# A change to a kernel

A Trainium2 kernel in raw Bass. Each change is traced through the code before it is run; then its result is given, and at the end why.

## The inputs

The reference program's inputs, by name, type and shape:

~~~text
L0_attn_x: float32 [8, 256, 128]
L0_attn_Wz: float32 [128, 128]
L0_attn_bz: float32 [128]
L0_attn_Wh: float32 [128, 128]
L0_attn_bh: float32 [128]
L0_ffn_Wqkv: float32 [6, 128, 3072]
L0_ffn_q_scale: float32 [6, 64]
L0_ffn_k_scale: float32 [6, 64]
L0_ffn_Wo: float32 [6, 1024, 128]
L0_ffn_ln_g: float32 [6, 128]
L0_ffn_ln_b: float32 [6, 128]
L0_ffn_W1: float32 [6, 128, 682]
L0_ffn_b1: float32 [6, 682]
L0_ffn_W2: float32 [6, 341, 128]
L0_ffn_b2: float32 [6, 128]
L1_attn_Wqa: float32 [128, 64]
L1_attn_Wqb: float32 [64, 128]
L1_attn_Wkva: float32 [128, 32]
L1_attn_Wkvb: float32 [32, 64]
L1_attn_Wout: float32 [128, 128]
L1_attn_bout: float32 [128]
L1_ffn_W1: float32 [8, 128, 512]
L1_ffn_b1: float32 [8, 512]
L1_ffn_W2: float32 [8, 512, 128]
L1_ffn_b2: float32 [8, 128]
L1_ffn_Wg: float32 [128, 8]
L1_ffn_bg: float32 [8]
~~~

## The kernel

This version passes the check below. Parts that the changes do not touch are left out, as marked.

~~~python
import math
from contextlib import ExitStack
import numpy as np
import concourse.bass as bass
from concourse import mybir
from concourse.bass import ds
F32 = mybir.dt.float32
BF16 = mybir.dt.bfloat16
I32 = mybir.dt.int32
U32 = mybir.dt.uint32
ALU = mybir.AluOpType
ACT = mybir.ActivationFunctionType
AX = mybir.AxisListType
P = 128
D = 128
NB, SEQ = 8, 256
NT = SEQ // P
DEPTH = 6
HEADS, DH = 16, 64
INNER = HEADS * DH
WIN = 32
# ... lines 22 to 25 left out
UPB = NT * 2
FF = int(D * 4 * 2 / 3)
FC = math.ceil(FF / P)
FSZ = [min(P, FF - P * c) for c in range(FC)]
# ... lines 30 to 32 left out
EC = DFF // P
# ... lines 34 to 40 left out
NR_STEPS = 11
WL_STEPS = NR_STEPS + 3
LN_STEPS = NR_STEPS + 4
CONST_COLS = {}
_at = 0
for _name, _n in (("ident", P), ("rot", NT * 4 * DH), ("rope", 2 * SEQ), ("rowmask", GRP), ("zsel", P), ("iota", NE),
# ... lines 47 to 50 left out
class Signal:
    def __init__(self, sem, per=1, credit=0):
        self.sem, self.per, self.credit = sem, per, credit
    def after(self, n, k=None):
        return (n + self.credit) * self.per + (self.per if k is None else k) if self.per > 1 else n + self.credit + 1
    def start(self, eng):
        if self.credit:
            eng.sem_inc(self.sem, self.credit * self.per)
def steps(eng, count, lag):
    for s in range(lag):
        yield s, (lambda d, s=s: s >= d)
    with eng.Fori(lag, count) as s:
        yield s, (lambda d: True)
    for s in range(count, count + lag):
        yield s, (lambda d, s=s: s - d < count)
def mixed_kernel(nc, A, out):
    with ExitStack() as ctx:
        def sb(name, shape, dt=F32):
            return ctx.enter_context(nc.sbuf_tensor(name, shape, dt))
        def sig(name, per=1, credit=0):
            return Signal(ctx.enter_context(nc.semaphore(name)), per, credit)
        bank = [ctx.enter_context(nc.psum_tensor(f"bank{i}", [P, 512], F32)) for i in range(8)]
# ... lines 73 to 76 left out
        ident = cst("ident")
# ... lines 78 to 85 left out
        lnin = sb("lnin", [P, SEQ])
        lns = sb("lns", [P, SEQ])
        lnk = sb("lnk", [P, NT, P])
        lnx = sb("lnx", [P, NT, P])
        lnst = sb("lnst", [P, NT, 6])
        lnmv = sb("lnmv", [P, NT, 2])
# ... lines 92 to 98 stand in the diff
        wo = sb("wo", [P, HEADS // 2, D])
        qks = sb("qks", [P, 4, DH])
        rot = sb("rot_t", [P, NT, 4, DH])
# ... lines 102 to 107 left out
        sc8 = sb("sc8", [P, UPB, HH])
# ... lines 109 to 115 left out
        vS = sb("vS", [P, UPB, 2, HP, DH])
# ... lines 117 to 125 left out
        w1 = sb("w1", [P, 2 * FF])
        w2 = sb("w2", [P, FC, D])
        lngb = sb("lngb", [P, 2])
        b1c = sb("b1c", [P, 2, FC])
        b2c = sb("b2c", [P, 1])
        gs = sb("gs", [P, FC, SEQ])
        hT = sb("hT", [P, 2, FC, SEQ])
# ... lines 133 to 147 left out
        cpT = [vS[:, i].rearrange("p e q d -> p (e q d)") for i in range(UPB)] + [t1[:, i].rearrange("p h d -> p (h d)") for i in range(2)]
# ... lines 149 to 170 left out
        eh = wqkv[:, 0:2 * EC * SEQ].rearrange("p (m c k) -> p m c k", m=2, c=EC)
# ... lines 172 to 180 left out
        ln_in = sig("ln_in", credit=1)
        ln_t1 = sig("ln_t1", credit=1)
        ln_tok = sig("ln_tok", credit=1)
        ln_stats = sig("ln_stats", credit=1)
        ln_chain = sig("ln_chain", per=NR_STEPS + 3)
        ln_t2 = sig("ln_t2", credit=1)
        ln_out = sig("ln_out", credit=1)
# ... lines 188 to 194 left out
        q_mm, k_mm, v_mm = (sig(x, credit=1) for x in ("q_mm", "k_mm", "v_mm"))
# ... lines 196 to 198 left out
        q_sq, k_sq, v_ev = (sig(x, credit=2) for x in ("q_sq", "k_sq", "v_ev"))
# ... lines 200 to 203 left out
        nr_chain = sig("nr_chain", per=NR_STEPS, credit=2)
        sc_done = sig("sc_done", credit=2)
        u_res = sig("u_res", credit=6)
# ... lines 207 to 213 stand in the diff
        add_u = sig("add_u")
        cswap, cvones = sig("cswap"), sig("cvones")
        lat_mm, lat_ev, c_pq, c_pk, c_pv = (sig(x, credit=2) for x in ("lat_mm", "lat_ev", "c_pq", "c_pk", "c_pv"))
# ... lines 217 to 228 left out
        credited = {
            "pe": (ln_t1, ln_t2, q_mm, k_mm, v_mm, qt_mm, kt_mm, s_mm, pt_mm, o_mm, ot_mm, y_mm, h_mm, f_mm,
                   lat_mm, c_pq, c_pk, c_pv, c_s, c_pt, c_o, c_z, c_y, e_down),
            "act": (ln_out, ln_tok, q_sq, k_sq, v_ev, qt_ev, kt_ev, p_exp, pt_ev, ot_ev, g_act,
                    cv_ev, lat_ev, c_oev, c_exp, c_ptev, e_gelu),
            "dve": (ln_in, ln_stats, q_mul, k_mul, s_max, s_nb, p_sum, p_inv, o_norm,
                    ss_red, nr_chain, sc_done, u_res, h_mul, f_res,
# ... lines 236 to 239 left out
        LA_LOADS, LF_LOADS = 8, 10
        LN_F, LN_C = 0, DEPTH * NB
        def hold(eng):
            eng.sem_inc(held.sem, 1)
        def col(t, a):
            return t[:, a:a + 1]
        def wide_turn(pe, w, g, src, bank_):
            for t in range(TG):
                mm = pe.transpose(bank_[:, t * P:(t + 1) * P], src(g * TG + t), ident)
            mm.then_inc(w_turn.sem, 1)
        def wide_stats(dve, tok, g):
            for t in range(g * TG, (g + 1) * TG):
                ins = dve.bn_stats(wst[:, t, :], tok[:, t, :])
            return ins
        def wide_normalise(dve, w, tok):
# ... lines 255 to 259 left out
            dve.tensor_scalar(wve[:, :], wmv[:, :, 1], EPS, None, ALU.add).then_inc(w_chain.sem, 1)
            rsqrt(dve, wy[:, :], wve[:, :], wt[:, :], w_chain, w, 3)
            dve.wait_ge(w_chain.sem, w_chain.after(w))
            for g in range(NGR):
                for t in range(g * TG, (g + 1) * TG):
                    ins = dve.tensor_scalar(wnorm[:, t, :], tok[:, t, :], wmv[:, t, 0:1], wy[:, t:t + 1], ALU.subtract, ALU.mult)
                ins.then_inc(w_norm.sem, 1)
        def wide_back(pe, w, g, bank_):
            pe.wait_ge(w_norm.sem, w_norm.after(NGR * w + g))
            for t in range(TG):
                mm = pe.transpose(bank_[:, t * P:(t + 1) * P], wnorm[:, g * TG + t, :], ident)
            mm.then_inc(w_back.sem, 1)
# ... lines 272 to 289 stand in the diff
                mm = pe.transpose(dst[:, t * P:(t + 1) * P], lnx[:, t, :], ident)
            mm.then_inc(ln_t2.sem, 1)
        def rsqrt(dve, y, v, tmp, chain, n, first, lo=0, hi=NR_STEPS):
            for k in range(lo, hi):
# ... lines 294 to 297 left out
                elif k == 1:
                    ins = dve.tensor_scalar(y.bitcast(I32), tmp.bitcast(I32), -1.0, MAGIC, ALU.mult, ALU.add)
                elif k % 3 == 2:
                    ins = dve.tensor_tensor(tmp, y, y, ALU.mult)
                elif k % 3 == 0:
                    ins = dve.scalar_tensor_tensor(out=tmp, in0=tmp, scalar=-0.5, in1=v, op0=ALU.mult, op1=ALU.mult)
                else:
# ... lines 305 to 316 stand in the diff
                    hold(dve)
                    for t in range(NT):
                        ins = dve.bn_aggr(lnmv[:, t, :], lnst[:, t, :])
                    ins.then_inc(ln_chain.sem, 1)
                elif k == 2:
                    dve.wait_ge(ln_chain.sem, ln_chain.after(i, 2))
                    dve.tensor_scalar(lnve[:, :], lnmv[:, :, 1], EPS, None, ALU.add).then_inc(ln_chain.sem, 1)
                elif k < 3 + NR_STEPS:
                    rsqrt(dve, lny[:, :], lnve[:, :], lnt[:, :], ln_chain, i, 3, k - 3, k - 2)
# ... lines 326 to 332 stand in the diff
                    ins.then_inc(ln_stats.sem, 1)
        def seq_cols(b, n=SEQ, off=0):
            return ds(b * SEQ + off, n) if not isinstance(b, int) else slice(b * SEQ + off, b * SEQ + off + n)
        def shifted_copy(dve, dst, b):
            h = D // 2
# ... lines 338 to 345 stand in the diff
                    yield bs, B, j, (lambda d, j=j, live=live: live((d - j + UPB - 1) // UPB)), (lambda d, n0=n0, j=j: n0 + j - d)
        def attention_pe(pe, layer):
            for bs, B, j, live, unit in units(pe, layer):
                if live(0):
                    n, h, t = unit(0), j // NT, j % NT
                    if j == 0:
                        pe.wait_ge(xs_in.sem, xs_in.after(layer * (NB + 1) + bs))
                    xt = xs[:, t * P:(t + 1) * P]
                    pe.wait_ge(q_sq.sem, q_sq.after(n - 1))
                    pe.matmul(bank[0][:, :], xt, wqkv[:, h * 512:(h + 1) * 512], start=True, stop=True).then_inc(q_mm.sem, 1)
# ... lines 356 to 368 stand in the diff
                    pe.wait_ge(pt_ev.sem, pt_ev.after(n - 1))
                    for p in range(HP):
                        mm = pe.transpose(bank[6][:, p * P:(p + 1) * P],
                                          pr[:, (j - L_P) % 2, 2 * p:2 * p + 2, :].rearrange("q h k -> q (h k)"), ident)
                    mm.then_inc(pt_mm.sem, 1)
                if live(L_O):
                    n = unit(L_O)
                    pe.wait_ge(o_norm.sem, o_norm.after(n))
                    if live(L_S):
                        pe.wait_ge(kt_ev.sem, kt_ev.after(unit(L_S)))
                    else:
                        pe.wait_ge(ot_ev.sem, ot_ev.after(n - 1))
                    for p in range(HP):
# ... lines 382 to 387 stand in the diff
                    pe.wait_ge(qt_ev.sem, qt_ev.after(n))
                    pe.wait_ge(kt_ev.sem, kt_ev.after(n))
                    pe.wait_ge(p_exp.sem, p_exp.after(n - 1))
# ... lines 391 to 398 left out
                if live(L_T):
                    n, par = unit(L_T), (j - L_T) % 2
                    pe.wait_ge(q_add.sem, q_add.after(n))
                    pe.wait_ge(qt_ev.sem, qt_ev.after(n - 1))
                    for p in range(HP):
                        mm = pe.transpose(bank[3][:, p * P:(p + 1) * P], qr[:, par, p * P:(p + 1) * P], ident)
                    mm.then_inc(qt_mm.sem, 1)
                if live(L_P):
                    n = unit(L_P)
                    jj = (j - L_P) % UPB
                    h, t = jj // NT, jj % NT
                    pe.wait_ge(pt_ev.sem, pt_ev.after(n))
                    pe.wait_ge(v_dma[jj].sem, v_dma[jj].after(B if j >= L_P else B - 1))
# ... lines 412 to 418 left out
                if live(L_T):
                    n, par = unit(L_T), (j - L_T) % 2
                    pe.wait_ge(k_norm.sem, k_norm.after(n))
                    pe.wait_ge(ot_ev.sem, ot_ev.after(n - 3))
                    for p in range(HP):
                        mm = pe.transpose(bank[4][:, p * P:(p + 1) * P],
                                          kr[:, par, 2 * p:2 * p + 2, :].rearrange("q h k -> q (h k)"), ident)
                    mm.then_inc(kt_mm.sem, 1)
                if live(L_O):
                    n, jj = unit(L_O), (j - L_O) % UPB
                    h, t = jj // NT, jj % NT
# ... lines 430 to 435 stand in the diff
                    mm.then_inc(y_mm.sem, 1)
        def attention_act(act, layer):
            for bs, B, j, live, unit in units(act, layer):
                if live(0):
                    n = unit(0)
                    act.wait_ge(k_mm.sem, k_mm.after(n))
                    act.wait_ge(sq_half.sem, sq_half.after(n - 1))
# ... lines 443 to 448 stand in the diff
                                   bank[2][:, :].rearrange("p (q e d) -> p q e d", e=2, d=DH), ACT.Copy).then_inc(v_ev.sem, 1)
                if live(L_P):
                    n = unit(L_P)
                    act.wait_ge(pt_mm.sem, pt_mm.after(n))
                    act.wait_ge(o_mm.sem, o_mm.after(n - 1))
                    act.activation(pT[:, :, :].rearrange("p a b -> p (a b)"), bank[6][:, :], ACT.Copy).then_inc(pt_ev.sem, 1)
                if live(L_O):
                    n = unit(L_O)
                    jj = (j - L_O) % UPB
                    h, t = jj // NT, jj % NT
                    act.wait_ge(ot_mm.sem, ot_mm.after(n))
                    act.activation(attT[:, h * HP:(h + 1) * HP, t * P:(t + 1) * P],
                                   bank[4][:, :].rearrange("p (a b) -> p a b", a=HP), ACT.Copy).then_inc(ot_ev.sem, 1)
                if live(L_S):
                    n = unit(L_S)
# ... lines 464 to 467 left out
                    for hd in range(HH):
                        ins = act.activation(pr[:, par, hd, :], bank[5][:, hd * 64:(hd + 1) * 64], ACT.Exp,
                                             scale=sc8[:, (j - L_S) % UPB, hd:hd + 1], bias=nbias[:, par, hd:hd + 1])
                    ins.then_inc(p_exp.sem, 1)
                if live(L_T):
                    n = unit(L_T)
                    jj = (j - L_T) % UPB
                    h, t = jj // NT, jj % NT
                    act.wait_ge(qt_mm.sem, qt_mm.after(n))
                    act.activation(qT[:, :, :].rearrange("p a b -> p (a b)"), bank[3][:, :], ACT.Copy).then_inc(qt_ev.sem, 1)
                    act.wait_ge(kt_mm.sem, kt_mm.after(n))
                    for e in range(2):
                        ins = act.activation(kBD[64 * e:64 * e + 64, h, :, e, WIN + t * P:WIN + (t + 1) * P],
                                             bank[4][64 * e:64 * e + 64, :].rearrange("p (a b) -> p a b", a=HP), ACT.Copy)
                    ins.then_inc(kt_ev.sem, 1)
        def attention_dve(dve, layer):
            dve.wait_ge(tabs.sem, layer + 1)
            for bs, B, j, live, unit in units(dve, layer):
                if j == 0 and isinstance(bs, int) and bs == 0:
                    dve.wait_ge(f_res.sem, f_res.after(B - 1))
                    dve.wait_ge(v_mm.sem, v_mm.after(unit(0) - 1))
                    shifted_copy(dve, xs, 0).then_inc(xs_in.sem, 1)
                def factors(lag, lo, hi):
                    if live(lag):
                        if lo == 0:
                            n = unit(lag)
                            dve.wait_ge(ss_red.sem, ss_red.after(n, 2))
# ... lines 495 to 500 stand in the diff
                        n = unit(0)
                        src = bank[m][:, :].rearrange("p (h d) -> p h d", d=DH)
                        swp = bank[m][:, :].rearrange("p (h s d) -> p h s d", h=HH, s=2)[:, :, ::-1, :]
                        tab = rot[:, t, 2 * m:2 * m + 2, :]
                        dve.wait_ge(mm.sem, mm.after(n))
                        dve.wait_ge(add.sem, add.after(n - 1))
                        dve.tensor_tensor(t1[:, m], src, tab[:, 0, :].unsqueeze(1).broadcast_to([P, HH, DH]), ALU.mult)
                    factors(L_T, 4 + 2 * m, 5 + 2 * m)
                    if live(0):
                        dve.tensor_tensor(t2[:, m].rearrange("p h (s d) -> p h s d", s=2), swp,
                                          tab[:, 1, :].rearrange("p (s d) -> p s d", s=2).unsqueeze(1).broadcast_to([P, HH, 2, DH // 2]),
                                          ALU.mult).then_inc(mul.sem, 1)
                    factors(L_T, 5 + 2 * m, 6 + 2 * m)
                if live(L_P):
# ... lines 515 to 525 stand in the diff
                    dve.wait_ge(s_mm.sem, s_mm.after(n))
                    dve.tensor_reduce(mx[:, par, :], bank[5][:, :].rearrange("p (h k) -> p h k", h=HH), AX.X, ALU.max).then_inc(s_max.sem, 1)
                if live(L_S):
                    dve.wait_ge(s_max.sem, s_max.after(n))
                    dve.wait_ge(sc_done.sem, sc_done.after(n))
# ... lines 531 to 552 stand in the diff
                    dve.wait_ge(p_inv.sem, p_inv.after(n))
# ... lines 554 to 560 stand in the diff
                    dve.wait_ge(y_mm.sem, y_mm.after(n))
                    dve.wait_ge(u_res.sem, u_res.after(n - NT))
                    dve.tensor_tensor(u, u, bank[2][:, 0:P], ALU.add).then_inc(u_res.sem, 1)
        def attention_pool(pool, layer):
            pool.wait_ge(ld_wa.sem, (layer + 1) * 16 * LA_LOADS)
            pool.wait_ge(k_mul.sem, k_mul.after(layer * NB * UPB - 1))
            for t in range(NT):
                ins = pool.tensor_tensor(rot[:, t], rot_base[:, t], qks[:, :, :], ALU.mult)
            ins.then_inc(tabs.sem, 1)
            for bs, B, j, live, unit in units(pool, layer):
                if live(0):
                    n, par = unit(0), j % 2
                    pool.wait_ge(q_mul.sem, q_mul.after(n))
                    pool.wait_ge(qt_mm.sem, qt_mm.after(n - 2))
                    pool.tensor_tensor(qr[:, par, :].rearrange("p (h d) -> p h d", h=HH), t1[:, 0], t2[:, 0], ALU.add).then_inc(q_add.sem, 1)
# ... lines 576 to 578 left out
                    pool.tensor_tensor(sqh[:, :, :], sq[:, :, 0:DH // 2], sq[:, :, DH // 2:], ALU.add).then_inc(sq_half.sem, 1)
                if live(L_T):
                    n, par = unit(L_T), (j - L_T) % 2
# ... lines 582 to 584 left out
                    pool.tensor_tensor(kr[:, par], kr0[:, :, :], rn[:, HH:].unsqueeze(2).broadcast_to([P, HH, DH]),
                                       ALU.mult).then_inc(k_norm.sem, 1)
                if live(0):
                    n = unit(0)
                    pool.wait_ge(k_mul.sem, k_mul.after(n))
                    pool.wait_ge(k_norm.sem, k_norm.after(n - 1))
                    pool.tensor_tensor(kr0[:, :, :], t1[:, 1], t2[:, 1], ALU.add).then_inc(k_add.sem, 1)
        def value_moves(h, t, j):
            for e in range(2):
                base = 64 * e
                for w in range(t * NWT, (t + 1) * NWT + 1):
                    lo = w * WIN - WIN
                    a, b = max(lo, t * P), min(lo + 2 * WIN, (t + 1) * P)
                    if w < NW and a < b:
                        yield (vBD[base + a - lo:base + b - lo, h, w, e, :, :], vS[a - t * P:b - t * P, j, e, :, :])
        def attention_sp(sp, layer):
            with sp.Fori(0, NB) as b:
                B = layer * NB + b
                for j in range(UPB):
                    n = B * UPB + j
                    sp.wait_ge(v_ev.sem, v_ev.after(n))
                    hold(sp)
                    sp.wait_ge(o_mm.sem, o_mm.after(n - 3))
                    for dst, src in value_moves(j // NT, j % NT, j):
                        sp.dma_start(dst, src).then_inc(v_dma[j].sem, 16)
        def gated_cols(s, c):
            if isinstance(s, int):
                return hT[0:FSZ[c], s % 2, c, :]
# ... lines 613 to 688 stand in the diff
            def row(name):
                return A[name][ds(layer, 1)]
            half = DH // 2
            sp.wait_ge(y_mm.sem, y_mm.after(layer * NB * UPB - 1))
# ... lines 693 to 698 left out
            sp.dma_start(wqkv[:, :], row("L0_ffn_Wqkv").rearrange("l p n -> (l p) n")).then_inc(ld_wa.sem, 16)
            sp.dma_start(wo[:, :, :], row("L0_ffn_Wo").rearrange("l (c p) n -> p (l c) n", p=P)).then_inc(ld_wa.sem, 16)
            sp.wait_ge(f_res.sem, f_res.after(layer * NB - 1))
            hold(sp)
            full = (FC - 1) * P
            sp.dma_start(w1[:, :], row("L0_ffn_W1").rearrange("l p n -> (l p) n")).then_inc(ld_wf.sem, 16)
            v = row("L0_ffn_W2")
            sp.dma_start(w2[:, 0:FC - 1, :], v[:, 0:full, :].rearrange("l (c p) n -> p (l c) n", p=P)).then_inc(ld_wf.sem, 16)
            sp.dma_start(w2[0:FF - full, FC - 1, :], v[:, full:FF, :].rearrange("l p n -> (l p) n")).then_inc(ld_wf.sem, 16)
            v = row("L0_ffn_b1")
            for m in range(2):
                o = m * FF
                sp.dma_start(b1c[:, m, 0:FC - 1], v[:, o:o + full].rearrange("l (c p) -> p (l c)", p=P), allow_slow_non_contiguous=True).then_inc(ld_wf.sem, 16)
                sp.dma_start(b1c[0:FF - full, m, FC - 1:FC], v[:, o + full:o + FF].rearrange("l p -> p l"), allow_slow_non_contiguous=True).then_inc(ld_wf.sem, 16)
            for m, name in enumerate(("L0_ffn_ln_g", "L0_ffn_ln_b")):
                sp.dma_start(lngb[:, m:m + 1], row(name).rearrange("l p -> p l"), allow_slow_non_contiguous=True).then_inc(ld_wf.sem, 16)
            sp.dma_start(b2c[:, 0:1], row("L0_ffn_b2").rearrange("l p -> p l"), allow_slow_non_contiguous=True).then_inc(ld_wf.sem, 16)
        def tail_loads(sp):
            def load(dst, src, **how):
                sp.dma_start(dst, src, **how).then_inc(ld_tail.sem, 16)
# ... lines 719 to 743 left out
        def gru_pe(pe):
            pe.wait_ge(ld_const.sem, 16)
            pe.wait_ge(ld_x.sem, 16)
            for g in range(NGR):
                for t in range(TG):
                    mm = pe.transpose(bank[g][:, t * P:(t + 1) * P], xtok[:, TG * g + t, :], ident)
# ... lines 750 to 772 left out
        def gru_act(act):
# ... lines 774 to 777 left out
            def keep(g):
                act.wait_ge(w_turn.sem, w_turn.after(g))
                act.activation(xtok[:, g * TG:(g + 1) * TG, :].rearrange("p t d -> p (t d)"), bank[4 + g][:, :],
                               ACT.Copy).then_inc(w_keep.sem, 1)
            for g in range(NGR):
# ... lines 783 to 785 left out
                act.activation(zs, bank[2 * (g % 2)][:, :], ACT.Sigmoid, bias=bzh[:, 0:1]).then_inc(z_sig.sem, 1)
# ... lines 787 to 792 left out
        def gru_dve(dve):
# ... lines 794 to 803 left out
            def scan(g):
# ... lines 805 to 807 left out
                dve.tensor_scalar(za, zs, -1.0, 1.0, ALU.mult, ALU.add).then_inc(gru_a.sem, 1)
                dve.scalar_tensor_tensor(out=zb, in0=bank[2 * (g % 2) + 1][:, :], scalar=bzh[:, 1:2], in1=zs,
                                         op0=ALU.add, op1=ALU.mult).then_inc(gru_b.sem, 1)
# ... lines 811 to 814 left out
                for q in range(GW // SEQ):
                    c = slice(q * SEQ, (q + 1) * SEQ)
                    ins = dve.tensor_tensor_scan(hs[:, c], za[:, c], zb[:, c], 0.0, ALU.mult, ALU.add)
# ... lines 818 to 820 left out
                dve.tensor_tensor(x, x, hs, ALU.add).then_inc(gru_res.sem, 1)
# ... lines 822 to 842 left out
        def lat_pe(pe):
# ... lines 844 to 846 left out
            pe.wait_ge(f_res.sem, f_res.after(DEPTH * NB - 1))
            low, high = bank[0][:, 0:SEQ], bank[0][:, SEQ:2 * SEQ]
            for s, live in steps(pe, NB, 2):
                for g in range(NG):
# ... lines 851 to 867 left out
                    if ok:
# ... lines 869 to 871 left out
                        for q in range(4):
                            mm = pe.transpose(bank[3][:, q * P:(q + 1) * P], cp[:, k % 3, q * P:(q + 1) * P], ident)
# ... lines 874 to 912 left out
                        for t in range(NT):
                            mm = pe.matmul(bank[2][:, t * 32:(t + 1) * 32], ckva[:, t * P:(t + 1) * P], wvb[:, :], start=True, stop=True)
                        mm.then_inc(c_pv.sem, 1)
# ... lines 916 to 922 stand in the diff
                            pe.wait_ge(ln_out.sem, ln_out.after(LN_C + s))
                            pe.matmul(low[0:QL, :], wqa[:, :], xnT[:, :], start=True, stop=True)
                            pe.matmul(high[0:KVL, :], wkva[:, :], xnT[:, :], start=True, stop=True).then_inc(lat_mm.sem, 1)
# ... lines 926 to 935 left out
        def lat_act(act):
            act.preload_act_table(ACT.Exp)
            for s, live in steps(act, NB, 2):
                for g in range(NG):
                    ok, lag, k = lagged(g, G_T, live)
                    if ok:
# ... lines 942 to 945 left out
                        act.activation(cpT[k % NTB], bank[3][:, :], ACT.Copy).then_inc(c_ptev.sem, 1)
                    if live(1):
# ... lines 948 to 952 left out
                        for hh in range(nh):
                            ins = act.activation(cp[:, g % 3, hh * n:(hh + 1) * n], bank[5 + g % 3][:, hh * n:(hh + 1) * n],
                                                 ACT.Exp, scale=QD ** -0.5, bias=cnb[:, g % 3, hh:hh + 1])
                        ins.then_inc(c_exp.sem, 1)
                    for t, slot in ((0, 7), (1, 3)):
                        c, ok = (s - 1, live(1)) if t == 0 else (s - 2, live(2))
                        if g == slot and ok:
                            act.wait_ge(c_o.sem, c_o.after(3 * c + 2 * t))
# ... lines 961 to 968 stand in the diff
                            act.activation(xnT[:, :], bank[0][:, SEQ:2 * SEQ], ACT.Copy).then_inc(ln_out.sem, 1)
                        if g == 7:
                            act.wait_ge(lat_mm.sem, lat_mm.after(s))
                            act.wait_ge(c_pq.sem, c_pq.after(s - 1))
                            act.wait_ge(c_pv.sem, c_pv.after(s - 1))
                            act.activation(cqa[:, :], bank[0][0:QL, 0:SEQ], ACT.Copy)
                            act.activation(ckva[:, :], bank[0][0:KVL, SEQ:2 * SEQ], ACT.Copy).then_inc(lat_ev.sem, 1)
                    if live(1) and g == 3:
# ... lines 977 to 979 left out
                        act.activation(cvn[:, :, :, :].rearrange("p t r d -> p (t r d)"), bank[2][:, 0:NT * KVH * QD],
                                       ACT.Copy).then_inc(cv_ev.sem, 1)
        def lat_dve(dve):
            dve.wait_ge(f_res.sem, f_res.after(DEPTH * NB - 1))
            dve.tensor_tensor(xT[:, :], xT[:, :], uT[:, 0:NB * SEQ], ALU.add).then_inc(add_u.sem, 1)
            dve.wait_ge(add_u.sem, 1)
            dve.wait_ge(ld_tail.sem, 16 * TAIL_LOADS)
            for s, live in steps(dve, NB, 2):
                for g in range(NG):
                    if live(0) and g == 0:
                        dve.wait_ge(ln_t1.sem, ln_t1.after(LN_C + s - 1))
                        dve.tensor_copy(lnin[:, :], xT[:, seq_cols(s)]).then_inc(ln_in.sem, 1)
                    i = LN_C + s
                    norm = live(0) and 1 <= g <= 5
# ... lines 994 to 1000 left out
                    if norm:
                        ln_normalise(dve, i, 3 * g - 3, 3 * g - 2)
                    if live(1):
                        dve.wait_ge(c_max.sem, c_max.after(G))
                        dve.wait_ge(c_exp.sem, c_exp.after(G - 3))
                        dve.tensor_scalar(cnb[:, g % 3, 0:nh], cmx[:, 0:nh], -(QD ** -0.5), None, ALU.mult).then_inc(c_nb.sem, 1)
                    if norm:
                        ln_normalise(dve, i, 3 * g - 2, 3 * g)
# ... lines 1009 to 1014 left out
                    for t, slot in ((0, 1), (1, 9)):
                        c = s - 2
                        if g == slot and live(2):
                            dve.wait_ge(c_z.sem, c_z.after(2 * c + t))
                            dve.wait_ge(c_y.sem, c_y.after(c - 1))
                            dve.tensor_tensor(con[:, t, :], cos_[:, t, :], bank[2][:, :], ALU.mult).then_inc(c_nrm.sem, 1)
                    if g == 11 and live(2):
                        c = s - 2
                        dve.wait_ge(c_y.sem, c_y.after(c))
                        dve.scalar_tensor_tensor(out=xT[:, seq_cols(c)], in0=bank[2][:, 0:SEQ], scalar=boutc[:, 0:1],
                                                 in1=xT[:, seq_cols(c)], op0=ALU.add, op1=ALU.add).then_inc(c_res.sem, 1)
                    if live(0):
                        if g == 8:
                            dve.wait_ge(c_pk.sem, c_pk.after(s))
                            dve.wait_ge(c_ck.sem, c_ck.after(s - 1))
                            dve.tensor_tensor(ct[:, 1, :], bank[0][:, :], rope, ALU.mult).then_inc(c_mk.sem, 1)
                        if g == 9:
                            dve.wait_ge(c_pq.sem, c_pq.after(s))
                            dve.wait_ge(c_cq.sem, c_cq.after(s - 1))
                            dve.tensor_tensor(ct[:, 0, :], bank[0][:, :], rope, ALU.mult).then_inc(c_mq.sem, 1)
        def lat_pool(pool):
            pool.wait_ge(add_u.sem, 1)
            def prepare(s):
                def mask_keys(j, k0, k1):
                    pool.tensor_tensor(ckm[:, j:j + 2, k0:k1], ck[:, k0:k1].unsqueeze(1).broadcast_to([P, 2, k1 - k0]),
                                       cst("rowmask")[:, j:j + 2].unsqueeze(2).broadcast_to([P, 2, k1 - k0]),
                                       ALU.mult).then_inc(c_ckm.sem, 1)
                pool.wait_ge(c_mk.sem, c_mk.after(s))
                pool.tensor_tensor(ck[:, :], ct[:, 1, 0:SEQ], ct[:, 1, SEQ:], ALU.add).then_inc(c_ck.sem, 1)
# ... lines 1044 to 1046 left out
                pool.tensor_tensor(cq[:, 0:P], ct[:, 0, 0:P], ct[:, 0, SEQ:SEQ + P], ALU.add)
# ... lines 1048 to 1051 left out
                pool.tensor_tensor(cq[:, P:SEQ], ct[:, 0, P:SEQ], ct[:, 0, SEQ + P:], ALU.add).then_inc(c_cq.sem, 1)
# ... lines 1053 to 1059 left out
            with pool.Fori(1, NB) as s:
# ... lines 1061 to 1063 left out
        def lat_sp(sp):
# ... lines 1065 to 1068 left out
            with sp.Fori(0, NB) as c:
# ... lines 1070 to 1080 left out
        def gate_pe(pe):
# ... lines 1082 to 1093 left out
            for g in range(NGR):
                for t in range(TG):
                    mm = pe.transpose(bank[4 + g][0:NE, t * P:(t + 1) * P], wA[:, g * TG + t, :], ident)
# ... lines 1097 to 1103 left out
        def gate_act(act):
            for g in range(NGR):
                act.wait_ge(w_turn.sem, w_turn.after(NGR + g))
                act.activation(acc[:, g * GW:(g + 1) * GW], bank[g][:, :], ACT.Copy).then_inc(w_keep.sem, 1)
# ... lines 1108 to 1111 left out
            for g in range(NGR):
                act.wait_ge(d_wT.sem, d_wT.after(g))
                act.activation(dwT[:, g * GW:(g + 1) * GW], bank[4 + g][0:NE, :], ACT.Copy).then_inc(d_wTev.sem, 1)
        GATE_STEPS = 11
        def gate_dve(dve):
# ... lines 1117 to 1153 left out
            for g in range(NGR):
                a = acc[:, g * GW:(g + 1) * GW]
                dve.wait_ge(d_b2.sem, d_b2.after(g))
                dve.tensor_tensor(a, a, bank[g][:, :], ALU.add).then_inc(d_acc.sem, 1)
# ... lines 1158 to 1182 left out
        def experts_act(act):
            act.preload_act_table(ACT.Gelu)
            for s, e, first, second, n in expert_slots(act):
                if first:
                    act.wait_ge(e_down.sem, e_down.after(n - 2))
                    for hb in range(2):
                        act.wait_ge(e_up.sem, e_up.after(2 * n + hb))
                        for c in range(2):
                            ch = 2 * hb + c
                            ins = act.activation(eh[:, e % 2, ch, :], bank[2 * (e % 2) + hb][:, c * SEQ:(c + 1) * SEQ], ACT.Gelu,
                                                 bias=b1e[:, e * EC + ch:e * EC + ch + 1])
# ... lines 1194 to 1213 left out
        def _(sp):
# ... lines 1215 to 1226 left out
            sp.wait_ge(y_mm.sem, y_mm.after(DEPTH * NB * UPB - 1))
# ... lines 1228 to 1230 left out
            with sp.Fori(0, NB) as b:
                sp.wait_ge(e_acc.sem, e_acc.after(NE * b + NE - 1))
                hold(sp)
                sp.dma_start(out[ds(b, 1)].rearrange("b (t p) d -> p (b t) d", p=P),
                             acc[:, seq_cols(b)].rearrange("p (t d) -> p t d", t=NT)).then_inc(st_out.sem, 16)
            sp.wait_ge(st_out.sem, 16 * NB)
        @block.gpsimd
        def _(pool):
# ... lines 1239 to 1246 left out
            pool.tensor_copy(identb[:, :], ident).then_inc(cast_done.sem, 1)
# ... lines 1248 to 1298 left out
def constants():
# ... lines 1300 to 1307 left out
    tok = np.arange(SEQ, dtype=f32)
# ... lines 1309 to 1311 left out
    scale = base[None, :] ** power[:, None]
# ... lines 1313 to 1356 left out
~~~

## The check

Each version is built for the chip and then run in the instruction-level simulator with its race detector on. The run must end, and the outputs must be finite and agree with the reference within bounds. A version can fail by a data race, a semaphore race, a deadlock, NaN or inf, wrong values, a read of memory that it has not written, or a refusal by the build. The simulator fills memory that was never written with NaN and refuses most reads of bytes that still belong to an earlier tile.

## Change 1, to the kernel above

~~~diff
--- before.py
+++ after.py
@@ -92,7 +92,8 @@
         lnve = sb("lnve", [P, NT])
         lny = sb("lny", [P, NT])
         lnt = sb("lnt", [P, NT])
-        xnT = sb("xnT", [P, SEQ])
+        xnF = sb("xnF", [P, NB * SEQ])
+        xnT = xnF[:, 0:SEQ]
         wzh = sb("wzh", [P, 2, D])
         bzh = sb("bzh", [P, 2])
         wqkv = sb("wqkv", [P, 3 * INNER])
@@ -207,7 +208,6 @@
         sq_half, q_add, k_add, k_norm = (sig(x, credit=2) for x in ("sq_half", "q_add", "k_add", "k_norm"))
         v_dma = [sig(f"v_dma{j}", per=16 * (10 if j % NT == 0 else 8), credit=1) for j in range(UPB)]
         ld_wf = sig("ld_wf")
-        f_in = sig("f_in")
         h_mm, f_mm = sig("h_mm", per=FC, credit=2), sig("f_mm", credit=3)
         g_act, h_mul = sig("g_act", per=FC, credit=1), sig("h_mul", per=FC, credit=2)
         f_res = sig("f_res", credit=NB)
@@ -272,18 +272,17 @@
         def wide_out(act, w, g, bank_, dst):
             act.wait_ge(w_back.sem, w_back.after(NGR * w + g))
             act.activation(dst[:, g * GW:(g + 1) * GW], bank_[:, :], ACT.Copy).then_inc(w_out.sem, 1)
-        def ln_turn_in(pe, i, src, filled):
-            pe.wait_ge(filled[0].sem, filled[0].after(filled[1]))
+        def ln_turn_in(pe, i, src, dst):
+            pe.wait_ge(ln_in.sem, ln_in.after(i))
             pe.wait_ge(ln_tok.sem, ln_tok.after(i - 1))
             for t in range(NT):
-                mm = pe.transpose(bank[0][:, t * P:(t + 1) * P], src[:, t * P:(t + 1) * P], ident)
+                mm = pe.transpose(dst[:, t * P:(t + 1) * P], src[:, t * P:(t + 1) * P], ident)
             mm.then_inc(ln_t1.sem, 1)
-        def ln_keep(act, i):
-            act.wait_ge(ln_chain.sem, ln_chain.after(i, 1))
+        def ln_keep(act, i, src):
+            act.wait_ge(ln_t1.sem, ln_t1.after(i))
             act.wait_ge(ln_stats.sem, ln_stats.after(i - 1))
-            act.activation(lnk[:, :, :].rearrange("p t d -> p (t d)"), bank[0][:, 0:SEQ], ACT.Copy).then_inc(ln_tok.sem, 1)
-        def ln_turn_out(pe, i, dst=None):
-            dst = bank[1][:, 0:SEQ] if dst is None else dst
+            act.activation(lnk[:, :, :].rearrange("p t d -> p (t d)"), src, ACT.Copy).then_inc(ln_tok.sem, 1)
+        def ln_turn_out(pe, i, dst):
             pe.wait_ge(ln_stats.sem, ln_stats.after(i))
             pe.wait_ge(ln_out.sem, ln_out.after(i - 1))
             for t in range(NT):
@@ -305,12 +304,11 @@
                     ins = dve.scalar_tensor_tensor(out=y, in0=tmp, scalar=1.5, in1=y, op0=ALU.add, op1=ALU.mult)
                 ins.then_inc(chain.sem, 1)
         def ln_normalise(dve, i, lo=0, hi=LN_STEPS):
-            tok = bank[0][:, 0:NT * P].rearrange("p (t d) -> p t d", t=NT)
             for k in range(lo, hi):
                 if k == 0:
-                    dve.wait_ge(ln_t1.sem, ln_t1.after(i))
+                    dve.wait_ge(ln_tok.sem, ln_tok.after(i))
                     for t in range(NT):
-                        ins = dve.bn_stats(lnst[:, t, :], tok[:, t, :])
+                        ins = dve.bn_stats(lnst[:, t, :], lnk[:, t, :])
                     ins.then_inc(ln_chain.sem, 1)
                 elif k == 1:
                     dve.wait_ge(ln_chain.sem, ln_chain.after(i, 1))
@@ -326,7 +324,6 @@
                 else:
                     dve.wait_ge(ln_chain.sem, ln_chain.after(i))
                     dve.wait_ge(ln_t2.sem, ln_t2.after(i - 1))
-                    dve.wait_ge(ln_tok.sem, ln_tok.after(i))
                     for t in range(NT):
                         ins = dve.tensor_scalar(lnx[:, t, :], lnk[:, t, :], lnmv[:, t, 0:1], lny[:, t:t + 1],
                                                 ALU.subtract, ALU.mult)
@@ -338,8 +335,9 @@
             dve.tensor_copy(dst[0:h, :], uT[0:h, seq_cols(b)])
             return dve.tensor_copy(dst[h:D, 1:SEQ], uT[h:D, seq_cols(b, SEQ - 1)])
         L_T, L_S, L_P, L_O = 1, 2, 3, 4
+        L_N = UPB + 1
         def units(eng, layer):
-            for bs, live in steps(eng, NB, 1):
+            for bs, live in steps(eng, NB, 2):
                 B = layer * NB + bs
                 n0 = B * UPB
                 for j in range(UPB):
@@ -356,13 +354,14 @@
                     pe.wait_ge(k_mul.sem, k_mul.after(n - 1))
                     pe.matmul(bank[1][:, :], xt, wqkv[:, INNER + h * 512:INNER + (h + 1) * 512],
                               start=True, stop=True).then_inc(k_mm.sem, 1)
-                    pe.wait_ge(v_ev.sem, v_ev.after(n - 1))
-                    pe.wait_ge(u_res.sem, u_res.after(n - L_O - 1))
-                    if j == 0:
-                        if isinstance(bs, int) and bs == 0:
-                            pe.wait_ge(f_res.sem, f_res.after(B - 1))
-                    pe.matmul(bank[2][:, :], xt, wqkv[:, 2 * INNER + h * 512:2 * INNER + (h + 1) * 512],
-                              start=True, stop=True).then_inc(v_mm.sem, 1)
+                if live(L_N + j) and j in (1, 3):
+                    i = LN_F + B - 2
+                    pe.wait_ge(v_ev.sem, v_ev.after(unit(1)))
+                    pe.wait_ge(u_res.sem, u_res.after(unit(L_O + 1)))
+                    if j == 1:
+                        ln_turn_in(pe, i, lns, bank[2][:, 0:SEQ])
+                    else:
+                        ln_turn_out(pe, i, bank[2][:, 0:SEQ])
                 if live(L_P):
                     n = unit(L_P)
                     pe.wait_ge(p_exp.sem, p_exp.after(n))
@@ -382,6 +381,18 @@
                         mm = pe.transpose(bank[4][:, p * P:(p + 1) * P],
                                           ob[:, (j - L_O) % 2, 2 * p:2 * p + 2, :].rearrange("q h k -> q (h k)"), ident)
                     mm.then_inc(ot_mm.sem, 1)
+                if live(0):
+                    n = unit(0)
+                    pe.wait_ge(v_ev.sem, v_ev.after(n - 1))
+                    pe.wait_ge(u_res.sem, u_res.after(n - L_O - 1))
+                    if j == 0:
+                        if isinstance(bs, int) and bs == 0:
+                            pe.wait_ge(f_res.sem, f_res.after(B - 1))
+                    if j in (1, 3) and live(L_N + j):
+                        read, i = (ln_tok if j == 1 else ln_out), LN_F + B - 2
+                        pe.wait_ge(read.sem, read.after(i))
+                    pe.matmul(bank[2][:, :], xt, wqkv[:, 2 * INNER + h * 512:2 * INNER + (h + 1) * 512],
+                              start=True, stop=True).then_inc(v_mm.sem, 1)
                 if live(L_S):
                     n = unit(L_S)
                     h, t = (j - L_S) % UPB // NT, (j - L_S) % NT
@@ -430,6 +441,9 @@
                     pe.wait_ge(ot_ev.sem, ot_ev.after(n))
                     pe.wait_ge(v_ev.sem, v_ev.after(unit(0) if live(0) else n))
                     pe.wait_ge(u_res.sem, u_res.after(n - 1))
+                    if j in (1, 3) and live(L_N + j) and not live(0):
+                        read, i = (ln_tok if j == 1 else ln_out), LN_F + B - 2
+                        pe.wait_ge(read.sem, read.after(i))
                     for c in range(HP):
                         mm = pe.matmul(bank[2][:, 0:P], wo[:, h * HP + c, :], attT[:, h * HP + c, t * P:(t + 1) * P],
                                        start=(c == 0), stop=(c == HP - 1))
@@ -443,6 +457,14 @@
                     act.activation(sq[:, HH:, :], bank[1][:, :].rearrange("p (h d) -> p h d", d=DH), ACT.Square).then_inc(k_sq.sem, 1)
                     act.wait_ge(q_mul.sem, q_mul.after(n))
                     act.activation(sq[:, 0:HH, :], bank[0][:, :].rearrange("p (h d) -> p h d", d=DH), ACT.Square).then_inc(q_sq.sem, 1)
+                if live(L_N + j) and j == 1:
+                    ln_keep(act, LN_F + B - 2, bank[2][:, 0:SEQ])
+                if live(L_N + j) and j == 3:
+                    act.wait_ge(ln_t2.sem, ln_t2.after(LN_F + B - 2))
+                    act.wait_ge(ld_wf.sem, (layer + 1) * 16 * LF_LOADS)
+                    act.activation(xnF[:, seq_cols(bs - 2)], bank[2][:, 0:SEQ], ACT.Identity, bias=lngb[:, 1:2],
+                                   scale=lngb[:, 0:1]).then_inc(ln_out.sem, 1)
+                if live(0):
                     act.wait_ge(v_mm.sem, v_mm.after(n))
                     act.wait_ge(v_dma[j].sem, v_dma[j].after(B - 1))
                     act.activation(vS[:, j, :, :, :].rearrange("p e q d -> p q e d"),
@@ -495,6 +517,9 @@
                             dve.wait_ge(k_norm.sem, k_norm.after(n - 1))
                             dve.wait_ge(sc_done.sem, sc_done.after(n - 1))
                         rsqrt(dve, rn[:, :], ss[:, :], rnt[:, :], nr_chain, unit(lag), 0, lo, hi)
+                def norm(at, lo, hi):
+                    if j == at and live(L_N + j):
+                        ln_normalise(dve, LN_F + B - 2, lo, hi)
                 t = j % NT
                 for m, (mm, mul, add) in enumerate(((q_mm, q_mul, q_add), (k_sq, k_mul, k_add))):
                     if live(0):
@@ -515,11 +540,13 @@
                     n, par = unit(L_P), (j - L_P) % 2
                     dve.wait_ge(p_exp.sem, p_exp.after(n))
                     dve.tensor_reduce(psm[:, par, :], pr[:, par], AX.X, ALU.add).then_inc(p_sum.sem, 1)
+                norm(2, 6, 7)
                 factors(L_T, 8, 9)
                 if live(L_P):
                     dve.wait_ge(p_sum.sem, p_sum.after(n))
                     dve.wait_ge(o_norm.sem, o_norm.after(n - 2))
                     dve.reciprocal(rinv[:, par, :], psm[:, par, :]).then_inc(p_inv.sem, 1)
+                norm(2, 7, 8)
                 factors(L_T, 9, NR_STEPS)
                 if live(L_S):
                     n, par = unit(L_S), (j - L_S) % 2
@@ -531,22 +558,27 @@
                     dve.wait_ge(p_exp.sem, p_exp.after(n - 2))
                     dve.scalar_tensor_tensor(out=nbias[:, par, :], in0=mx[:, par, :], scalar=-1.0,
                                              in1=sc8[:, (j - L_S) % UPB, :], op0=ALU.mult, op1=ALU.mult).then_inc(s_nb.sem, 1)
+                norm(2, 8, 9)
                 if live(L_T):
                     n, jj = unit(L_T), (j - L_T) % UPB
                     dve.wait_ge(nr_chain.sem, nr_chain.after(n))
                     dve.wait_ge(p_exp.sem, p_exp.after(n - UPB))
                     dve.tensor_scalar(sc8[:, jj, :], rn[:, 0:HH], 8.0, None, ALU.mult).then_inc(sc_done.sem, 1)
+                norm(2, 9, 10)
                 if live(0):
                     n = unit(0)
                     dve.wait_ge(sq_half.sem, sq_half.after(n))
                     dve.wait_ge(nr_chain.sem, nr_chain.after(n - 1))
                     dve.tensor_reduce(ss[:, :], sqh[:, :, :], AX.X, ALU.add).then_inc(ss_red.sem, 1)
+                norm(1, 0, 1)
                 if j == UPB - 1 and live(0):
                     dve.wait_ge(v_mm.sem, v_mm.after(unit(0)))
                     shifted_copy(dve, xs, bs + 1).then_inc(xs_in.sem, 1)
                 if live(0):
                     dve.wait_ge(ss_red.sem, ss_red.after(n, 1))
                     dve.tensor_scalar(ss[:, :], ss[:, :], 1e-24, None, ALU.max).then_inc(ss_red.sem, 1)
+                norm(1, 1, 2)
+                norm(2, 10, 11)
                 if live(L_P):
                     n, par = unit(L_P), (j - L_P) % 2
                     dve.wait_ge(o_mm.sem, o_mm.after(n))
@@ -554,7 +586,17 @@
                     dve.wait_ge(ot_mm.sem, ot_mm.after(n - 2))
                     dve.tensor_tensor(ob[:, par], bank[7][:, :].rearrange("p (h d) -> p h d", h=HH),
                                       rinv[:, par, :].unsqueeze(2).broadcast_to([P, HH, DH]), ALU.mult).then_inc(o_norm.sem, 1)
-                factors(0, 0, 4)
+                norm(1, 2, 3)
+                norm(2, 11, 12)
+                for k in range(4):
+                    factors(0, k, k + 1)
+                    if k < 3:
+                        norm(1, 3 + k, 4 + k)
+                        norm(2, 12 + k, 13 + k)
+                if j == 0 and live(L_N + j):
+                    dve.wait_ge(u_res.sem, u_res.after(unit(L_N)))
+                    dve.wait_ge(ln_t1.sem, ln_t1.after(LN_F + B - 3))
+                    shifted_copy(dve, lns, bs - 2).then_inc(ln_in.sem, 1)
                 if live(L_O):
                     n = unit(L_O)
                     u = uT[:, seq_cols(bs if j >= L_O else bs - 1, P, (j - L_O) % NT * P)]
@@ -613,76 +655,46 @@
             return hT[0:FSZ[c], ds(s % 2, 1), c, :].rearrange("p m k -> p (m k)")
         def mlp_pe(pe, layer):
             pe.wait_ge(ld_wf.sem, (layer + 1) * 16 * LF_LOADS)
-            for s, live in steps(pe, NB, 2):
+            pe.wait_ge(u_res.sem, u_res.after((layer + 1) * NB * UPB - 1))
+            for s, live in steps(pe, NB, 1):
                 B = layer * NB + s
                 if live(0):
-                    ln_turn_in(pe, LN_F + B, lns, (f_in, layer * (NB + 1) + s))
-                if live(1):
-                    ln_turn_out(pe, LN_F + B - 1)
-                    pe.wait_ge(ln_out.sem, ln_out.after(LN_F + B - 1))
+                    pe.wait_ge(ln_out.sem, ln_out.after(LN_F + B))
                     for c in range(FC):
-                        pe.wait_ge(h_mul.sem, h_mul.after(B - 2, c + 1))
+                        pe.wait_ge(h_mul.sem, h_mul.after(B - 1, c + 1))
                         for m in range(2):
                             o = m * FF + c * P
-                            mm = pe.matmul(bank[3 + c][0:FSZ[c], m * SEQ:(m + 1) * SEQ], w1[:, o:o + FSZ[c]], xnT[:, :],
+                            mm = pe.matmul(bank[3 + c][0:FSZ[c], m * SEQ:(m + 1) * SEQ], w1[:, o:o + FSZ[c]], xnF[:, seq_cols(s)],
                                            start=True, stop=True)
                         mm.then_inc(h_mm.sem, 1)
-                if live(2):
-                    pe.wait_ge(h_mul.sem, h_mul.after(B - 2))
-                    pe.wait_ge(f_res.sem, f_res.after(B - 3))
-                    if isinstance(s, int) and s == 2:
-                        pe.wait_ge(u_res.sem, u_res.after((layer + 1) * NB * UPB - 1))
+                if live(1):
+                    pe.wait_ge(h_mul.sem, h_mul.after(B - 1))
+                    pe.wait_ge(f_res.sem, f_res.after(B - 2))
                     for c in range(FC):
-                        mm = pe.matmul(bank[2][:, 0:SEQ], w2[0:FSZ[c], c, :], gated_cols(s - 2, c), start=(c == 0), stop=(c == FC - 1))
+                        mm = pe.matmul(bank[2][:, 0:SEQ], w2[0:FSZ[c], c, :], gated_cols(s - 1, c), start=(c == 0), stop=(c == FC - 1))
                     mm.then_inc(f_mm.sem, 1)
         def mlp_act(act, layer):
-            act.wait_ge(ld_wf.sem, (layer + 1) * 16 * LF_LOADS)
-            for s, live in steps(act, NB, 1):
+            with act.Fori(0, NB) as s:
                 B = layer * NB + s
-                if live(1):
-                    act.wait_ge(ln_t2.sem, ln_t2.after(LN_F + B - 1))
-                    act.activation(xnT[:, :], bank[1][:, 0:SEQ], ACT.Identity, bias=lngb[:, 1:2], scale=lngb[:, 0:1]).then_inc(ln_out.sem, 1)
-                if live(0):
-                    ln_keep(act, LN_F + B)
-                if live(1):
-                    for c in range(FC):
-                        act.wait_ge(h_mm.sem, h_mm.after(B - 1, c + 1))
-                        act.wait_ge(h_mul.sem, h_mul.after(B - 2, c + 1))
-                        act.activation(gs[0:FSZ[c], c, :], bank[3 + c][0:FSZ[c], SEQ:2 * SEQ], ACT.Gelu,
-                                       bias=b1c[0:FSZ[c], 1, c:c + 1]).then_inc(g_act.sem, 1)
+                for c in range(FC):
+                    act.wait_ge(h_mm.sem, h_mm.after(B, c + 1))
+                    act.wait_ge(h_mul.sem, h_mul.after(B - 1, c + 1))
+                    act.activation(gs[0:FSZ[c], c, :], bank[3 + c][0:FSZ[c], SEQ:2 * SEQ], ACT.Gelu,
+                                   bias=b1c[0:FSZ[c], 1, c:c + 1]).then_inc(g_act.sem, 1)
         def mlp_dve(dve, layer):
             dve.wait_ge(ld_wf.sem, (layer + 1) * 16 * LF_LOADS)
-            dve.wait_ge(u_res.sem, u_res.after((layer + 1) * NB * UPB - 1))
-            dve.wait_ge(ln_t1.sem, ln_t1.after(LN_F + layer * NB - 1))
-            shifted_copy(dve, lns, 0).then_inc(f_in.sem, 1)
-            for s, live in steps(dve, NB, 2):
+            for s, live in steps(dve, NB, 1):
                 B = layer * NB + s
-                i = LN_F + B
-                def gated(c):
-                    dve.wait_ge(g_act.sem, g_act.after(B - 1, c + 1))
-                    dve.wait_ge(f_mm.sem, f_mm.after(B - 3))
-                    dve.scalar_tensor_tensor(out=gated_cols(s - 1, c), in0=bank[3 + c][0:FSZ[c], 0:SEQ],
-                                             scalar=b1c[0:FSZ[c], 0, c:c + 1], in1=gs[0:FSZ[c], c, :],
-                                             op0=ALU.add, op1=ALU.mult).then_inc(h_mul.sem, 1)
-                if live(0):
-                    ln_normalise(dve, i, 0, 1)
-                    shifted_copy(dve, lns, s + 1).then_inc(f_in.sem, 1)
-                    ln_normalise(dve, i, 1, 10)
+                for c in range(FC):
+                    if live(0):
+                        dve.wait_ge(g_act.sem, g_act.after(B, c + 1))
+                        dve.wait_ge(f_mm.sem, f_mm.after(B - 2))
+                        dve.scalar_tensor_tensor(out=gated_cols(s, c), in0=bank[3 + c][0:FSZ[c], 0:SEQ],
+                                                 scalar=b1c[0:FSZ[c], 0, c:c + 1], in1=gs[0:FSZ[c], c, :],
+                                                 op0=ALU.add, op1=ALU.mult).then_inc(h_mul.sem, 1)
                 if live(1):
-                    gated(0)
-                if live(0):
-                    ln_normalise(dve, i, 10, 12)
-                if live(1):
-                    gated(1)
-                if live(0):
-                    ln_normalise(dve, i, 12, 14)
-                if live(1):
-                    gated(2)
-                if live(0):
-                    ln_normalise(dve, i, 14, LN_STEPS)
-                if live(2):
-                    b = s - 2
-                    dve.wait_ge(f_mm.sem, f_mm.after(B - 2))
+                    b = s - 1
+                    dve.wait_ge(f_mm.sem, f_mm.after(B - 1))
                     dve.scalar_tensor_tensor(out=uT[:, seq_cols(b)], in0=bank[2][:, 0:SEQ], scalar=b2c[:, 0:1],
                                              in1=uT[:, seq_cols(b)], op0=ALU.add, op1=ALU.add).then_inc(f_res.sem, 1)
         def load_layer(sp, layer):
@@ -916,7 +928,7 @@
                     if live(0):
                         if g == 0:
                             pe.wait_ge(c_mq.sem, c_mq.after(s - 1))
-                            ln_turn_in(pe, LN_C + s, lnin, (ln_in, s))
+                            ln_turn_in(pe, LN_C + s, lnin, low)
                         if g == 6:
                             ln_turn_out(pe, LN_C + s, high)
                         if g == 7:
@@ -961,8 +973,8 @@
                             act.wait_ge(c_nrm.sem, c_nrm.after(2 * (c - 1) + t))
                             act.activation(cos_[:, t, :], obank[t][:, :], ACT.Copy).then_inc(c_oev.sem, 1)
                     if live(0):
-                        if g == 1:
-                            ln_keep(act, LN_C + s)
+                        if g == 0:
+                            ln_keep(act, LN_C + s, bank[0][:, 0:SEQ])
                         if g == 6:
                             act.wait_ge(ln_t2.sem, ln_t2.after(LN_C + s))
                             act.wait_ge(lat_mm.sem, lat_mm.after(s - 1))
~~~

### Trace

1. Hunks in order.
   - `xnT` becomes columns 0..255 of a new `xnF` [P, NB*SEQ], i.e. 8192 bytes per partition where 1024 stood.
   - `f_in` is removed; `ln_in` now counts every layer norm that goes through `ln_turn_in`.
   - `ln_turn_in`, `ln_keep` and `ln_turn_out` take their bank. `ln_keep` waits on `ln_t1`; `bn_stats` reads `lnk` after `ln_tok`.
   - `units` runs with lag 2; `L_N = UPB + 1 = 5`.
   - attention PE: the V matmul moves behind the P and O transposes; LN transposes go to bank 2 at j = 1 and 3, with `ln_tok`/`ln_out` waits before the next bank 2 write.
   - attention ACT: `ln_keep` at j = 1, scale and bias into `xnF` at j = 3.
   - attention DVE: `norm` pieces, plus the `lns` copy at j = 0.
   - MLP: the layer norm leaves it and its lag falls to 1.
   - latent part: `low` is passed to `ln_turn_in`; `ln_keep` moves to g == 0.

2. Loop indices. NB = 8, SEQ = 256, P = 128, so NT = 2 and UPB = NT * 2 = 4. `steps(eng, NB, 2)` yields 0 and 1 as ints, `Fori(2, 8)`, then 8 and 9 as ints. `live(L_N + j)` evaluates `(L_N + j - j + UPB - 1) // UPB` = 8 // 4 = 2. It is therefore false for bs = 0 and 1, true for 2..7, and true for bs = 8 and 9, where 8 - 2 and 9 - 2 are below 8. Eight norms per layer result, i = B - 2, which covers sequences 0..7.

3. `lns` copy at j = 0. `unit(L_N)` = n0 - 5. Sequence bs - 2 has units n0 - 8 .. n0 - 5, so `u_res.after(unit(L_N))` waits for its last residual. That update stands earlier on the same DVE queue, at j = 3 of the trip before. At bs = 9 in layer 0, n0 = 36 and the unit is 31, the layer's last. The overwrite of `lns` waits on `ln_t1.after(LN_F + B - 3)`, the norm before. Both waits are met.

4. `ln_in` numbering. Credit 1 gives `after(i)` = i + 2. After norm i the count is 1 + (i + 1) = i + 2. The latent part continues at `LN_C + s` with LN_C = 48, the number of earlier norms. `ln_in` stands in the printed `"dve"` credit tuple, so the counts agree.

5. Does the later V matmul make a cycle in a middle trip? The P transposes need `p_exp` of unit n - 3 and `pt_ev` of n - 4. The O transposes need `o_norm` of unit n - 4. ACT and DVE made all of these in the preceding step of `units`. ACT's new order is squares, norm, V evacuation, and PE's is Q, K, norm transposes, P, O, V. At j = 1, PE waits before V on `ln_tok`, whose ACT instruction depends on `ln_t1`, already issued by PE ahead of it. At j = 3, `ln_out` follows `ln_t2` in the same way. No cycle shows in the middle trips.

6. Norm chain on DVE. j = 1 runs steps 0, 1, 2 and then 3, 4, 5 through k = 0..2. j = 2 runs 6 through 11 and then 12, 13, 14. `LN_STEPS` = NR_STEPS + 4 = 15, so every step runs once and in order. The final step's `lnx` precedes PE's j = 3 wait on `ln_stats.after(i)`.

7. Bank 2 reuse in a middle trip, bs = 2, j = 1, layer 0. Here n0 = 8 and n = 9. PE waits `v_ev.after(unit(1))` = unit 8, the last V, and `u_res.after(unit(L_O + 1))` = unit 4, the last y written there (trip 8 handled unit 8 - 4 = 4). Both last readers of bank 2 are covered. The Trainium skill states that two engines on one bank and quadrant at once collide, so these waits are essential.

8. The same waits in the drain trips. The block is
   `if live(L_N + j) and j in (1, 3):`
   `pe.wait_ge(v_ev.sem, v_ev.after(unit(1)))`
   with no test of `live(1 )` or `live(0)`. Take layer 0, bs = 8, j = 1: n0 = 32 and `unit(1)` = 32 + 1 - 1 = 32. Layer 0 has units 0..31. What value is asked for? `v_ev` is `sig(x, credit=2)` with per = 1, so `after(32)` = 32 + 2 + 1 = 35.

9. What value can `v_ev` reach? The sole printed increment is `ACT.Copy).then_inc(v_ev.sem, 1)`, inside ACT's `if live(0):`. For bs = 8, `live(0)` is 8 < 8, false, so ACT adds nothing in the drain. Layer 0 gives 32 increments and the credit gives 2, total 34. The credit allows no slack: `after(31)` = 34 is precisely the count when unit 31 is evacuated, and SP's `sp.wait_ge(v_ev.sem, v_ev.after(n))` rests on that exactness. PE asks for 35 and the value stops at 34.

10. Could the next layer's first V evacuation supply the 35th? ACT would need `v_mm.after(32)`, from PE's V matmul of unit 32. That matmul lies in layer 1, after PE's present wait and after `mlp_pe` on the same queue. PE cannot reach it. ACT itself stops at `ln_keep`, waiting for `ln_t1` of norm 6, which PE would increment just behind the blocked wait. DVE stops at `norm(1, 0, 1)` on `ln_tok`. The waits close on each other.

11. Nearby guard for comparison: the y matmul uses `v_ev.after(unit(0) if live(0) else n)`, which selects a real unit in the drain. The new block has no such choice. At bs = 8, j = 3 it would ask for unit 34. At bs = 9, j = 1 its other wait, `u_res.after(unit(L_O + 1))`, would ask for 36 + 1 - 5 = 32, again past unit 31. These are later instances of one fault.

12. Remaining places. `xnF[:, seq_cols(bs - 2)]` at bs = 9 is sequence 7, in range. The MLP reads it after `ln_out.after(LN_F + B)`, and its opening `u_res` wait names the layer's last unit, 31, which exists. The `xnT` slice still serves the latent part. Space: growth is 7168 bytes per partition, and the total cannot be formed from the printed lines. The `lnk` overwrite is guarded by `ln_stats.after(i - 1)`.

13. Weighing. The first norms, in trips 2..7, have waits that real units satisfy. In layer 0's first drain trip, at j = 1, PE waits for 35 on a semaphore that ends at 34, on every schedule. No race found comes earlier. The forecast is a hang there.

Verdict before the run: it deadlocks (chance of passing: 4 in 100).

### Result

The version deadlocked.

~~~text
DeadlockException: Deadlock detected!
simulate(): machine quiescent with 6 timeline(s) still parked — deadlock:
  Core 0: PE waits for ACT, ACT waits for PE.
  The program has branches, so an instruction said to be still to come may never run.
  Core 0: PE is stuck at I-5657 (EventSemaphore, just before kernel.py:279): v_ev (Sem146) is 34 and must be >= 35. ACT I-808 (Activation, kernel.py:470) adds 1 on each pass of its loop, and ACT is stuck in that loop at I-1233; 11 more instructions would add to it.
  Core 0: ACT is stuck at I-1233 (RegisterAlu, just before kernel.py:284): ln_t1 (Sem113) is 7 and must be >= 8. PE I-5317 (Matmult, kernel.py:279) adds 1 on each pass of its loop, and PE is stuck in that loop at I-5657; 5 more instructions would add to it.
  Core 0: SP is stuck at I-91 (EventSemaphore, just before kernel.py:708): y_mm (Sem143) is 35 and must be >= 38. PE I-4961 (Matmult, kernel.py:448) adds 1 on each pass of its loop, and PE is stuck in that loop at I-5657; 11 more instructions would add to it.
  Core 0: PL is stuck at I-6973 (FusedRegOps, just before kernel.py:610): ld_wa (Sem131) is 128 and must be >= 256. SP I-96 (DMACopy, kernel.py:708) adds 16 on each pass of its loop, and SP is stuck in that loop at I-91; 7 more instructions would add to it.
  Core 0: DVE is stuck at I-3443 (TensorReduce, kernel.py:554): s_mm (Sem139) is 35 and must be >= 36. PE I-4785 (Matmult, kernel.py:406) adds 1 on each pass of its loop, and PE is stuck in that loop at I-5657; 11 more instructions would add to it.
~~~

## Trying a fix

Steps 8 and 9 found it: PE parks at `v_ev` 34 of 35, and ACT at `ln_t1` 7 of 8 is the partner in step 10. Both bank 2 waits need the layer's last unit as a cap; the `u_res` slip of step 11 is mended too.

~~~diff
--- before.py
+++ after.py
@@ -357,6 +357,7 @@
                 if live(L_N + j) and j in (1, 3):
                     i = LN_F + B - 2
-                    pe.wait_ge(v_ev.sem, v_ev.after(unit(1)))
-                    pe.wait_ge(u_res.sem, u_res.after(unit(L_O + 1)))
+                    last = (layer + 1) * NB * UPB - 1
+                    pe.wait_ge(v_ev.sem, v_ev.after(unit(1) if live(0) else last))
+                    pe.wait_ge(u_res.sem, u_res.after(unit(L_O + 1) if live(1) else last))
                     if j == 1:
                         ln_turn_in(pe, i, lns, bank[2][:, 0:SEQ])
~~~

In layer 0 both drain trips now ask `v_ev` for unit 31, which is 34. `u_res` is asked for units 28 and 30 at bs = 8 and for 31 at bs = 9, all updated by then, so bank 2 stays guarded. The middle trips are unchanged. The hang may have hidden a fault in the new MLP order or in the latent norm, where `ln_keep` moved to g == 0 among lines left out. Chance of passing: 84 in 100.

The patched version deadlocked.

~~~text
DeadlockException: Deadlock detected!
simulate(): machine quiescent with 6 timeline(s) still parked — deadlock:
  Core 0: PE waits for DVE, DVE waits for PE.
  The program has branches, so an instruction said to be still to come may never run.
  Core 0: PE is stuck at I-5665 (EventSemaphore, just before kernel.py:279): u_res (Sem162) is 35 and must be >= 38. DVE I-2599 (TensorTensor, kernel.py:606) adds 1 on each pass of its loop, and DVE is stuck in that loop at I-3443; 11 more instructions would add to it.
  Core 0: DVE is stuck at I-3443 (TensorReduce, kernel.py:555): s_mm (Sem139) is 35 and must be >= 36. PE I-4785 (Matmult, kernel.py:407) adds 1 on each pass of its loop, and PE is stuck in that loop at I-5665; 11 more instructions would add to it.
[cut]
~~~

### A second try, on top of the first

The first fault is gone: PE has passed the `v_ev` wait. The patch fell short in its `u_res` guard. Inside `units`, `live` takes a lag in units: at j = 1, `live(1)` becomes (1 - 1 + 3) // 4 = 0 trips and is false at bs = 8. PE therefore asked for `last` = 31, which is 31 + 6 + 1 = 38. DVE had added 29, for units 0..28, giving 35. PE's y matmuls and the S matmul of unit 31 stand behind the wait, so DVE's `s_mm` stays at 35 of 36. The message is cut after these two. The guard has to use the lag of its own unit: `live(L_O + 1)` gives (5 - j + 3) // 4 = 1 trip at j = 1 and 3, true at bs = 8, false at bs = 9.

~~~diff
--- before.py
+++ after.py
@@ -359,5 +359,5 @@
                     last = (layer + 1) * NB * UPB - 1
                     pe.wait_ge(v_ev.sem, v_ev.after(unit(1) if live(0) else last))
-                    pe.wait_ge(u_res.sem, u_res.after(unit(L_O + 1) if live(1) else last))
+                    pe.wait_ge(u_res.sem, u_res.after(unit(L_O + 1) if live(L_O + 1) else last))
                     if j == 1:
                         ln_turn_in(pe, i, lns, bank[2][:, 0:SEQ])
~~~

At bs = 8, j = 1 the wait is now for unit 28, 28 + 7 = 35, the value already reached. At j = 3 it is for unit 30, whose y matmul PE issued at j = 2. At bs = 9 both waits ask for unit 31, 38, complete by then. The `v_ev` guard needs no change, since `live(0)` is false in both drain trips. The MLP and the latent part have not run yet with the change and remain the risk. Chance of passing: 86 in 100.

The patched version passed the check.

The run confirms that both guards suffice for both drain trips and that no second fault follows. The patched version was not run on a chip. It cures the fault: middle trips keep their waits and the change is kept whole. Two forecasts err. The first said "`u_res` is asked for units 28 and 30 at bs = 8"; its patch asked for 31 there. The second's "both waits ask for unit 31, 38" gives only the `u_res` value; `v_ev` asks 34.

## Why change 1 failed

The deciding rule: a wait may not name a unit whose increment itself comes only after that wait, on the same queue or through another engine's waits. In a drain trip every unit past the layer's last is such a unit, and the credit leaves no slack that would let the wait pass early. Before the change, the layer norm stood in the MLP on banks 0 and 1, and the V matmul's waits lay under `live(0)`, so their unit indices were never past the layer's end.

The second rule comes from `units`: its `live` takes a lag in units and turns it into trips by j, so a guard that picks between a unit and the layer's last picks rightly if it passes a lag that comes to the same number of trips, at each j where it is used, as the lag of the unit that it guards; with another lag it may ask for a unit past the layer's last, or for the last while that increment still stands behind the wait. The `v_ev` guard tests `live(0)` for `unit(1)` and is right, since both lags come to 0 trips at j = 1 and 3. The first patch's `live(1)` also came to 0 trips, where `unit(L_O + 1)` needs 1. The second try's "The guard has to use the lag of its own unit" is therefore stricter than the rule.

A chip would hang too: the Trainium skill's hang page lists unsatisfiable semaphore waits as a cause.

The trace in hindsight. The forecast of the trace was right, and steps 8 and 9 decided it.

One side claim is false. Step 10: "DVE stops at `norm(1, 0, 1)` on `ln_tok`". DVE is parked earlier in that trip, at the `tensor_reduce` into `mx`, which waits for the score matmul of unit 32 + 1 - 2 = 31, also behind PE's wait.

Step 10's placing of `mlp_pe` between the layers rests on left-out lines. The later instances in step 11 recount correctly (units 34 and 32), but the failing run did not reach them; the patched version carries a guard for both.

To carry over. When a block is moved into a software-pipelined loop with its own lag, evaluate each unit index it waits on in the drain trips. A `live` test for the block's lag does not make a unit of a smaller lag exist. A guard that picks between a unit and the layer's last has to be false in each trip of its block in which the unit it protects does not exist, and true in each in which the unit exists and the last's increment comes only after the wait, and its lag has to be given in the units that `live` expects.
